# A change to a kernel

A Trainium2 kernel in raw Bass. Each change is traced through the code before it is run; then its result is given, and at the end why.

## The inputs

The reference program's inputs, by name, type and shape:

~~~text
x: float32 [8, 128, 256]
ctx_2048: float32 [8, 128, 256]
mask_BxS2_bk0: bool [8, 128]
g_xattn: float32 [2]
g_ffn: float32 [2]
L0_ffn_gate_w: float32 [256, 8]
L0_ffn_gate_b: float32 [8]
L0_ffn_w1: float32 [8, 256, 1024]
L0_ffn_b1: float32 [8, 1024]
L0_ffn_w2: float32 [8, 1024, 256]
L0_ffn_b2: float32 [8, 256]
L1_ffn_gate_w: float32 [64, 256]
L1_ffn_experts_w1: float32 [64, 176, 256]
L1_ffn_experts_w2: float32 [64, 256, 176]
L1_ffn_shared_gate_up: float32 [704, 256]
L1_ffn_shared_down: float32 [256, 352]
~~~

## The kernel

This version passes the check below. Parts that the changes do not touch are left out, as marked.

~~~python
import concourse.bass as bass
from concourse import mybir
from contextlib import ExitStack
F32 = mybir.dt.float32
F32R = mybir.dt.float32r
U8 = mybir.dt.uint8
ALU = mybir.AluOpType
ACT = mybir.ActivationFunctionType
AX_X = mybir.AxisListType.X
P = 128
B, S, D = 8, 128, 256
KD = D // P
TOK = B * S
HALF = TOK // 2
PAIRS = B // 2
E0, F0, TOP0 = 8, 1024, 2
E1, I1, TOP1, SH1 = 64, 176, 6, 352
EPS = 1e-5
NEG = -1e30
ROUNDS = 8
CH0 = F0 // P
EPR0 = E0 // ROUNDS
EPR1 = E1 // ROUNDS
CH1 = EPR1 * I1 // P
SHC = -(-SH1 // P)
SLOTS = CH1
CSLOTS = 4
SPAN0 = CH0 // 2
UNIT = (2, 2, 1, 1)
GROUPS_BEFORE = tuple(sum(B // u for u in UNIT[:n]) for n in range(4))
AHEAD = 3
COMB_AT = 3
STEPS0, STEPSH, STEPS1 = 2 * CH0 * ROUNDS, 2 * SHC, 2 * CH1 * ROUNDS
BASE_SH = STEPS0
BASE1 = STEPS0 + STEPSH
LAST = STEPS0 + STEPSH + STEPS1
WB_SH = CH0 * ROUNDS
WB1 = WB_SH + 2 * SHC
CREDIT = 2
def loads_before(layer, slot):
    if layer == 0:
        return 0
    return (ROUNDS if slot < CH0 else 0) + (1 if slot < 2 * SHC else 0)
def pieces(t):
    found, row = [], t * P
    while row < (t + 1) * P:
        expert = row // I1
        end = min((expert + 1) * I1, (t + 1) * P)
        found.append((expert, row - t * P, end - t * P))
        row = end
    return found
def spread_loads(slot, chunks):
    return sum(len(pieces(t)) for t in range(chunks) if t % CSLOTS == slot)
def flamingo_kernel(nc, x, ctx, ctx_t, mask, g_xattn, g_ffn, gate0, gate0_b, w0, b1, b2,
                    gate1, w1, w_shared, out):
    comb_rows = nc.dram_tensor("comb_rows", (2, E1, TOK), F32).ap()
    with ExitStack() as stack:
        def sb(name, shape, dt=F32):
            return stack.enter_context(nc.sbuf_tensor(name, shape, dt))
        def sem(name):
            return stack.enter_context(nc.semaphore(name))
        xs = sb("xs", [P, B, D])
        xn = sb("xn", [P, B, D])
        xn_t = sb("xn_t", [P, KD, TOK])
# ... lines 65 to 69 left out
        ident = sb("ident", [P, P])
# ... lines 71 to 83 left out
        gate_b_sb = sb("gate_b_sb", [E0, 1])
# ... lines 85 to 104 left out
        comb = sb("comb", [P, B, E1])
        comb_t = sb("comb_t", [E1, TOK])
        logit_t = comb_t[0:E0, :]
        comb_b = sb("comb_b", [P, CSLOTS, TOK])
# ... lines 109 to 111 left out
        ps_h = [stack.enter_context(nc.psum_tensor(f"ps_h{i}", [P, HALF], F32)) for i in range(2)]
        ps_a = [stack.enter_context(nc.psum_tensor(f"ps_a{i}", [P, HALF], F32)) for i in range(2)]
        ps_o = [stack.enter_context(nc.psum_tensor(f"ps_o{i}", [P, HALF], F32)) for i in range(4)]
        ps_r = [ps_o[2], ps_o[3], ps_h[0], ps_h[1], ps_a[0], ps_a[1], ps_o[2], ps_o[3]]
        ps_t = ps_h + ps_a
        def shared_banks(s):
            return ps_a if s == 1 else ps_h
        x_in = [sem(f"x_in{q}") for q in range(PAIRS)]
# ... lines 120 to 122 left out
        vec = sem("vec")
        gains_ready, moments_ready, rstd_ready, scale_ready, xn_ready = (
            sem(n) for n in ("gains_ready", "moments_ready", "rstd_ready", "scale_ready", "xn_ready"))
        xn_turned, xn_t_ready, xt_hi_ready = (sem(n) for n in ("xn_turned", "xn_t_ready", "xt_hi_ready"))
        xt_lo_ready = [sem("xt_lo_dve_ready"), sem("xt_lo_pool_ready")]
        score0_ready, max_ready, probs_ready, probs_turned, probs_t_ready, read0_ready = (
            sem(n) for n in ("score0_ready", "max_ready", "probs_ready", "probs_turned", "probs_t_ready", "read0_ready"))
        score1_done, score1_ready, read1_ready = (sem(n) for n in ("score1_done", "score1_ready", "read1_ready"))
        logits_done, shifted_ready, expo_ready, comb_ready, comb_turned, comb_t_ready, comb_out = (
            sem(n) for n in ("logits_done", "shifted_ready", "expo_ready", "comb_ready", "comb_turned", "comb_t_ready", "comb_out"))
# ... lines 133 to 135 left out
        up_done, linear_done, act_done, mult_done, hi_done, lo_done, down_done = (
            sem(n) for n in ("up_done", "linear_done", "act_done", "mult_done", "hi_done", "lo_done", "down_done"))
# ... lines 138 to 140 left out
        gated, logit_t_ready = sem("gated"), sem("logit_t_ready")
        first_turned, first_spread_dve, first_spread_act = (
            sem(n) for n in ("first_turned", "first_spread_dve", "first_spread_act"))
        block = stack.enter_context(nc.Block())
        @block.sync
        def _(sp):
            for q in range(PAIRS):
                sp.dma_start(xs[:, 2 * q:2 * q + 2, :], x[2 * q:2 * q + 2].rearrange("b s d -> s b d")).then_inc(x_in[q], 16)
            for q in range(PAIRS):
                sp.dma_start(ctx_tsb[:, 2 * q:2 * q + 2], ctx_t[:, 2 * q:2 * q + 2]).then_inc(ctx_t_in[q], 16)
            sp.dma_start(ctx_sb[:], ctx.rearrange("b s d -> s b d")).then_inc(ctx_in, 16)
            for dst, src in ((gate_sb[0][:], gate0), (gate_sb[1][:], gate1), (gate_b_sb[:], gate0_b.unsqueeze(1)),
                             (b1_sb[:], b1), (b2_sb[:], b2)):
                sp.dma_start(dst, src).then_inc(small_in, 16)
            def load_weights(block, t, split_no):
                if split_no is not None:
                    sp.wait_ge(w_split, split_no)
                sp.dma_start(stage[:, t, :], block).then_inc(w_in[t], 16)
            def spread0(i, part, steps_done):
                if steps_done is not None:
                    sp.wait_ge(mult_done, steps_done)
                sp.dma_start(comb_b[:, part, :], comb_rows[0, i].partition_broadcast(P)).then_inc(comb_in[part], 16)
            def spread1(i, t, steps_done):
                if steps_done is not None:
                    sp.wait_ge(mult_done, steps_done)
                for expert, first, end in pieces(t):
                    sp.dma_start(comb_b[first:end, t % CSLOTS, :],
                                 comb_rows1[i, expert].partition_broadcast(end - first)).then_inc(comb_in[t % CSLOTS], 16)
            def round0(i, first, last):
                for t in range(CH0):
                    if t % SPAN0 == 0 and not (first and t == 0):
                        spread0(i, t // SPAN0, None if first else
                                (i - 1) * (2 * CH0) + (2 * (t + SPAN0) + CREDIT))
                    if not last:
                        load_weights(w0_v[i + 1, t], t, i * CH0 + (t + 1))
                    elif t < 2 * SHC:
                        load_weights(w_shared[t], t, i * CH0 + (t + 1))
                    else:
                        load_weights(w1_v[0, t], t, i * CH0 + (t + 1))
            def round1(i, first, last):
                for t in range(CH1):
                    if t >= CSLOTS:
                        free = i * (2 * CH1) + (BASE1 + 2 * (t - CSLOTS + 1) + CREDIT)
                    elif first:
                        free = STEPS0 + CREDIT
                    else:
                        before = max(u for u in range(CH1) if u % CSLOTS == t)
                        free = (i - 1) * (2 * CH1) + (BASE1 + 2 * (before + 1) + CREDIT)
                    spread1(i, t, free)
                    if not last:
                        load_weights(w1_v[i + 1, t], t, i * CH1 + (WB1 + t + 1))
            w0_v = w0.rearrange("(i t) p n -> i t p n", t=CH0)
            w1_v = w1.rearrange("(i t) p n -> i t p n", t=CH1)
            comb_rows1 = comb_rows[1].rearrange("(i e) t -> i e t", e=EPR1)
            for t in range(CH0):
                load_weights(w0_v[0, t], t, None)
            for t in range(CH0, CH1):
                load_weights(w1_v[0, t], t, None)
            sp.wait_ge(comb_out, 16)
            round0(0, True, False)
            with sp.Fori(1, ROUNDS - 1) as i:
                round0(i, False, False)
            round0(ROUNDS - 1, False, True)
            for t in range(2 * SHC):
                load_weights(w1_v[0, t], t, WB_SH + t + 1)
            sp.wait_ge(comb_out, 32)
            round1(0, True, False)
            with sp.Fori(1, ROUNDS - 1) as i:
                round1(i, False, False)
            round1(ROUNDS - 1, False, True)
            for q in range(PAIRS):
                sp.wait_ge(out_ready, q + 1)
                sp.dma_start(out[2 * q:2 * q + 2].rearrange("b s d -> s b d"), xs[:, 2 * q:2 * q + 2, :]).then_inc(stored, 16)
            sp.wait_ge(stored, 16 * PAIRS)
        @block.gpsimd
        def _(pool):
            pool.memset(zero[:], 0.0).then_inc(const_ready, 1)
            pool.memset(ident[:], 0.0).then_inc(const_ready, 1)
            pool.memset(minus_half[:], -0.5).then_inc(const_ready, 1)
            pool.wait_ge(const_ready, 3)
# ... lines 221 to 234 left out
            def after_step(step):
                return step + 1 + CREDIT
            def lower_norm(n, q):
                pool.wait_ge(xt_hi_ready, PAIRS * n + q + 1)
                cols = slice(q * 2 * S, (q + 1) * 2 * S)
                pool.tensor_tensor(xt_lo[:, :, cols], xn_t[:, :, cols], xt_hi[:, :, cols].bitcast(F32),
                                   ALU.subtract).then_inc(xt_lo_ready[1], 1)
# ... lines 242 to 282 left out
        def _(pe):
            def turn_norm(n, q):
                for b in (2 * q, 2 * q + 1):
                    pe.wait_ge(xn_ready, (0, 1, 3)[n] * B + b + 1)
                    for k in range(KD):
                        m = nc.tensor.transpose(ps_t[q][:, k * 2 * S + (b % 2) * S:k * 2 * S + (b % 2 + 1) * S],
                                                xn[:, b, k * P:(k + 1) * P], ident[:])
                m.then_inc(xn_turned, 1)
            def three(dst, w, w_cols, moving, m_cols, start, stop):
                (hi_w, lo_w), (hi_m, lo_m) = w, moving
                nc.tensor.matmul(dst, w_cols(hi_w), m_cols(hi_m), start=start, stop=False)
                nc.tensor.matmul(dst, w_cols(hi_w), m_cols(lo_m), start=False, stop=False)
                return nc.tensor.matmul(dst, w_cols(lo_w), m_cols(hi_m), start=False, stop=stop)
            def up(dst, t, half, first_col):
                for k in range(KD):
                    m = three(dst, (w_hi, w_lo), lambda w: w[:, t, first_col + k * P:first_col + (k + 1) * P],
                              (xt_hi, xt_lo), lambda v: v[:, k, half * HALF:(half + 1) * HALF], k == 0, k == KD - 1)
                return m
            def down(t, half, start, stop):
                for d in range(KD):
                    m = three(ps_o[2 * d + half][:], (w_hi, w_lo), lambda w: w[:, t, D + d * P:D + (d + 1) * P],
                              (hid_hi, hid_lo), lambda v: v[:, half, :], start, stop)
                m.then_inc(down_done, 1)
            def up_step(half, t, step, block_no):
                if half == 0:
                    pe.wait_ge(w_split, block_no + 1)
                pe.wait_ge(act_done, step + 1)
                up(ps_h[half][:], t, half, 0).then_inc(up_done, 1)
            def round_steps(layer, i, last, begun=0):
                chunks = CH0 if layer == 0 else CH1
                base = 0 if layer == 0 else BASE1
                wbase = 0 if layer == 0 else WB1
                steps = 2 * chunks
                for s in range(steps):
                    ahead = s + 2
                    wrap = ahead >= steps
                    t, half = (ahead % steps) // 2, s % 2
                    if s >= begun and not (last and wrap):
                        up_step(half, t, i * steps + (base + ahead), i * chunks + (wbase + ahead // 2))
                    pe.wait_ge(lo_done, i * steps + (base + s + 1 + CREDIT))
                    down(s // 2, half, begun > 0 and s < 2, last and s >= steps - 2)
            def rounds(layer, first):
                with pe.Fori(first, ROUNDS - 1) as i:
                    round_steps(layer, i, False)
                round_steps(layer, ROUNDS - 1, True)
            def gate0_pair(q):
                pe.wait_ge(xn_t_ready, PAIRS + q + 1)
                for k in range(KD):
                    m = nc.tensor.matmul(ps_o[q // 2][0:E0, (q % 2) * 2 * S:(q % 2 + 1) * 2 * S], gate_sb[0][:, k, :],
                                         xn_t[:, k, q * 2 * S:(q + 1) * 2 * S], start=(k == 0), stop=(k == KD - 1))
                if q % 2:
                    m.then_inc(gated, 1)
            def turn_logits():
                pe.wait_ge(logit_t_ready, 2)
                for b in range(B):
                    m = nc.tensor.transpose(ps_o[2][:, b * E0:(b + 1) * E0], logit_t[:, b * S:(b + 1) * S],
                                            ident[0:E0, 0:E0])
                m.then_inc(logits_done, 1)
            def gate1_pair(q):
                pe.wait_ge(xn_t_ready, PAIRS * 2 + q + 1)
                for b in (2 * q, 2 * q + 1):
                    for k in range(KD):
                        m = nc.tensor.matmul(ps_o[0][:, b * E1:(b + 1) * E1], xn_t[:, k, b * S:(b + 1) * S],
                                             gate_sb[1][:, k, :], start=(k == 0), stop=(k == KD - 1))
                if q == PAIRS - 1:
                    m.then_inc(logits_done, 1)
            def score0(q):
                pe.wait_ge(ctx_t_in[q], 16)
                pe.wait_ge(xn_t_ready, q + 1)
                for b in (2 * q, 2 * q + 1):
                    for k in range(KD):
                        m = nc.tensor.matmul(ps_o[b // 4][:, (b % 4) * S:(b % 4 + 1) * S], xn_t[:, k, b * S:(b + 1) * S],
                                             ctx_tsb[:, b, k, :], start=(k == 0), stop=(k == KD - 1))
                if q % 2:
                    m.then_inc(score0_ready, 1)
            def turn_comb(layer, banks):
                experts = (E0, E1)[layer]
                pe.wait_ge(comb_ready, layer + 1)
                for b in range(B):
                    m = nc.tensor.transpose(banks[b // 4][0:experts, (b % 4) * S:(b % 4 + 1) * S],
                                            comb[:, b, 0:experts], ident[:])
                m.then_inc(comb_turned, 1)
# ... lines 365 to 393 left out
            for g in range(2):
# ... lines 395 to 401 left out
                for b in range(4 * g, 4 * g + 4):
                    nc.tensor.matmul(ps_t[b // 2][:, (b % 2) * D:(b % 2 + 1) * D], probs_t[:, b, :], ctx_sb[:, b, :],
                                     start=True, stop=True).then_inc(read0_ready, 1)
            pe.wait_ge(small_in, 16 * 5)
            turn_norm(1, 0)
            for q in range(1, PAIRS):
                turn_norm(1, q)
                gate0_pair(q - 1)
            gate0_pair(PAIRS - 1)
            for half in range(2):
                pe.wait_ge(xt_lo_ready[half], 2)
                up_step(half, 0, half, 0)
                if half == 0:
                    turn_logits()
            up_step(0, 1, 2, 1)
            pe.wait_ge(comb_ready, 1)
            for g in range(2):
                for b in range(4 * g, 4 * g + 4):
                    m = nc.tensor.matmul(ps_o[2 * g][:, (b % 4) * S:(b % 4 + 1) * S],
                                         comb[:, b, 0:1].broadcast_to([P, P]), ident[:], start=True, stop=True)
                m.then_inc(first_turned, 1)
                if g == 0:
                    turn_comb(0, (ps_o[1], ps_o[3]))
            up_step(1, 1, 3, 1)
            pe.wait_ge(first_spread_dve, 1)
            pe.wait_ge(first_spread_act, 1)
            pe.wait_ge(comb_t_ready, 2)
            round_steps(0, 0, False, begun=2)
            for d in range(KD):
# ... lines 431 to 446 left out
            for q in range(PAIRS):
                pe.wait_ge(xn_ready, 3 * B + q + 3)
                turn_norm(2, q)
                if q > 0:
                    gate1_pair(q - 1)
            gate1_pair(PAIRS - 1)
            for s in range(STEPSH):
                if s < 2:
                    pe.wait_ge(xt_lo_ready[s], 4)
# ... lines 456 to 458 left out
                if s >= 2:
                    pe.wait_ge(act_done, BASE_SH + before + 1 + CREDIT)
                up(shared_banks(s)[0][:], s // 2, s % 2, 0).then_inc(up_done, 1)
                if s % 2 == 0:
                    pe.wait_ge(w_split, WB_SH + SHC + s // 2 + 1)
                if s >= 2:
                    pe.wait_ge(mult_done, BASE_SH + before + 1 + CREDIT)
                up(shared_banks(s)[1][:], SHC + s // 2, s % 2, 0).then_inc(linear_done, 1)
                if s >= 1:
                    pe.wait_ge(lo_done, BASE_SH + s + CREDIT)
                    if s == 1:
                        pe.wait_ge(shifted_ready, 2)
                    down((s - 1) // 2, (s - 1) % 2, s < 3, False)
                if s == COMB_AT:
                    turn_comb(1, ps_a)
            pe.wait_ge(act_done, BASE1 + CREDIT)
            up_step(0, 0, BASE1, WB1)
            pe.wait_ge(mult_done, BASE1 + CREDIT)
# ... lines 477 to 482 left out
        def _(act):
            def norm(n, q):
                act.wait_ge(scale_ready, GROUPS_BEFORE[n] + q + 1)
                for b in range(UNIT[n] * q, UNIT[n] * (q + 1)):
                    nc.scalar.activation(xn[:, b, :], xs[:, b, :], ACT.Identity, bias=shift_n[:, b:b + 1],
                                         scale=rstd[:, b:b + 1]).then_inc(xn_ready, 1)
            def take_turned(n, q):
                act.wait_ge(xn_turned, PAIRS * n + q + 1)
                nc.scalar.activation(xn_t[:, :, q * 2 * S:(q + 1) * 2 * S],
                                     ps_t[q][:].rearrange("p (k t) -> p k t", k=KD), ACT.Copy).then_inc(xn_t_ready, 1)
            def upper_norm(n, q):
                act.wait_ge(xn_t_ready, PAIRS * n + q + 1)
                nc.scalar.activation(xt_hi[:, :, q * 2 * S:(q + 1) * 2 * S],
                                     xn_t[:, :, q * 2 * S:(q + 1) * 2 * S], ACT.Copy).then_inc(xt_hi_ready, 1)
            def exponent(layer):
                act.wait_ge(shifted_ready, layer + 1)
                n = B * (E0, E1)[layer]
                nc.scalar.activation(expo[:, 0:n], logit[:, 0:n], ACT.Exp).then_inc(expo_ready, 1)
            def take_comb(layer, banks):
                experts = (E0, E1)[layer]
                act.wait_ge(comb_turned, layer + 1)
                for g in range(2):
                    nc.scalar.activation(comb_t[0:experts, g * HALF:(g + 1) * HALF], banks[g][0:experts, :], ACT.Copy
                                         ).then_inc(comb_t_ready, 1)
                act.wait_ge(comb_t_ready, 2 * (layer + 1))
                act.dma_start(comb_rows[layer, 0:experts, :], comb_t[0:experts, :]).then_inc(comb_out, 16)
            def upper_half(half, step_no, hidden):
                act.wait_ge(mult_done, step_no + 1 + CREDIT)
                act.wait_ge(down_done, step_no + 1)
                nc.scalar.activation(hid_hi[:, half, :], hidden, ACT.Copy).then_inc(hi_done, 1)
            def activate(half, step_no, func, bias):
                act.wait_ge(up_done, step_no + 1)
                act.wait_ge(lo_done, step_no + 1)
                nc.scalar.activation(ps_a[half][:], ps_h[half][:], func, bias=bias).then_inc(act_done, 1)
            def step(half, step_no, func, bias):
                activate(half, step_no, func, bias)
                upper_half(half, step_no, ps_a[half][:])
            def shared_step(half, step_no, banks):
                act.wait_ge(up_done, step_no + 1)
                act.wait_ge(lo_done, step_no + 1)
                nc.scalar.activation(shared_act[:, half, :], banks[0][:], ACT.Silu).then_inc(act_done, 1)
                upper_half(half, step_no, shared_hid[:, half, :])
            def outputs(layer):
                for half in range(2):
                    act.wait_ge(down_done, (STEPS0, LAST)[layer] - 1 + half + CREDIT)
                    nc.scalar.activation(y_t[:, 0, half * HALF:(half + 1) * HALF], ps_o[half][:], ACT.Copy,
                                         scale=tanh_g[:, 2 + layer:3 + layer]).then_inc(y_ready_act, 1)
            act.dma_start(mask_sb[:], mask.partition_broadcast(P)).then_inc(mask_in, 16)
            act.dma_start(gains[:, 0:2], g_xattn.partition_broadcast(P)).then_inc(gains_in, 16)
            act.dma_start(gains[:, 2:4], g_ffn.partition_broadcast(P)).then_inc(gains_in, 16)
            nc.scalar.preload_act_table(ACT.Exp)
            norm(0, 0)
# ... lines 535 to 540 left out
            take_turned(0, 3)
            act.wait_ge(gains_in, 32)
            nc.scalar.activation(tanh_g[:], gains[:], ACT.Tanh).then_inc(gains_ready, 1)
            for g in range(2):
                act.wait_ge(max_ready, g + 1)
                for b in range(4 * g, 4 * g + 4):
                    nc.scalar.activation(probs[:, b, :], masked[:, b, :], ACT.Exp, bias=neg_max[:, b:b + 1],
                                         scale=float(D) ** -0.5, accum_out=row_sum[:, b:b + 1]).then_inc(probs_ready, 1)
                act.wait_ge(probs_turned, g + 1)
                nc.scalar.activation(probs_t[:, 4 * g:4 * g + 4, :].rearrange("p b s -> p (b s)"), ps_o[2 + g][:],
                                     ACT.Copy).then_inc(probs_t_ready, 1)
            norm(1, 0)
            for q in range(1, PAIRS):
                norm(1, q)
                take_turned(1, q - 1)
                if q > 1:
                    upper_norm(1, q - 2)
            take_turned(1, PAIRS - 1)
            upper_norm(1, PAIRS - 2)
            upper_norm(1, PAIRS - 1)
            act.wait_ge(small_in, 16 * 5)
            for half in range(2):
                act.wait_ge(gated, half + 1)
                nc.scalar.activation(logit_t[:, half * HALF:(half + 1) * HALF], ps_o[half][0:E0, :], ACT.Identity,
                                     bias=gate_b_sb[:]).then_inc(logit_t_ready, 1)
            exponent(0)
            nc.scalar.preload_act_table(ACT.Gelu_apprx_tanh)
            nc.scalar.activation(b1_round[:], b1_sb[:, 0:CH0], ACT.Copy).then_inc(bias_ready, 1)
            act.wait_ge(bias_ready, 1)
            for s in range(2):
                activate(s % 2, s, ACT.Gelu_apprx_tanh, b1_round[:, s // 2:s // 2 + 1])
            take_comb(0, (ps_o[1], ps_o[3]))
            act.wait_ge(first_turned, 2)
            nc.scalar.activation(comb_b[:, 0, HALF:TOK], ps_o[2][:], ACT.Copy).then_inc(first_spread_act, 1)
            for s in range(2):
                upper_half(s % 2, s, ps_a[s % 2][:])
            for s in range(2, 2 * CH0):
                step(s % 2, s, ACT.Gelu_apprx_tanh, b1_round[:, s // 2:s // 2 + 1])
            with act.Fori(1, ROUNDS) as i:
                nc.scalar.activation(b1_round[:], b1_sb[:, bass.ds(i * CH0, CH0)], ACT.Copy).then_inc(bias_ready, 1)
                act.wait_ge(bias_ready, i + 1)
                for s in range(2 * CH0):
                    step(s % 2, i * (2 * CH0) + s, ACT.Gelu_apprx_tanh, b1_round[:, s // 2:s // 2 + 1])
            nc.scalar.preload_act_table(ACT.Sigmoid)
            outputs(0)
            def weigh(b):
                act.wait_ge(score1_done, b + 1)
                if b >= 2:
                    act.wait_ge(read1_ready, b - 1)
                nc.scalar.activation(score1[:, b % 2, :], ps_o[b % 2][:], ACT.Sigmoid, scale=float(S) ** -0.5
                                     ).then_inc(score1_ready, 1)
# ... lines 592 to 609 left out
            weigh(7)
            for b in range(3, B):
                norm(3, b)
                if b >= 6:
                    take_turned(2, b - 6)
            take_turned(2, 2)
            upper_norm(2, 0)
            upper_norm(2, 1)
            take_turned(2, 3)
            upper_norm(2, 2)
            upper_norm(2, 3)
            nc.scalar.preload_act_table(ACT.Exp)
            exponent(1)
            for s in range(STEPSH):
                shared_step(s % 2, BASE_SH + s, shared_banks(s))
                if s == COMB_AT:
                    take_comb(1, ps_a)
            with act.Fori(0, ROUNDS) as i:
                for s in range(2 * CH1):
                    step(s % 2, i * (2 * CH1) + (BASE1 + s), ACT.Silu, 0.0)
            outputs(1)
        @block.vector
        def _(dve):
            count = [0]
            def link(ins):
                count[0] += 1
                ins.then_inc(vec, 1)
                dve.wait_ge(vec, count[0])
            def mark(ins):
                count[0] += 1
                ins.then_inc(vec, 1)
                return count[0]
            def layernorm(n, new_rows, lag):
                unit, groups = UNIT[n], B // UNIT[n]
                rows, stat, moment = {}, {}, {}
                def renew(q):
                    rows[q] = new_rows(q)
                def statistics(q):
                    if rows[q] is not None:
                        dve.wait_ge(vec, rows[q])
                    for b in range(unit * q, unit * (q + 1)):
                        m = nc.vector.bn_stats(stats[:, b, :], xs[:, b, :])
                    stat[q] = mark(m)
                def aggregate(q):
                    dve.wait_ge(vec, stat[q])
                    for b in range(unit * q, unit * (q + 1)):
                        m = nc.vector.bn_aggr(mean_var[:, b, :], stats[:, b, :])
                    moment[q] = mark(m)
                def moments(q):
                    part = slice(unit * q, unit * (q + 1))
                    dve.wait_ge(vec, moment[q])
                    nc.vector.tensor_scalar(mean_var[:, part, 1], mean_var[:, part, 1], EPS, None, ALU.add)
                    nc.vector.tensor_scalar(mean_var[:, part, 0], mean_var[:, part, 0], -1.0, None, ALU.mult
                                            ).then_inc(moments_ready, 1)
                if lag:
                    for q in range(groups + 1):
                        if q < groups:
                            renew(q)
                        if q > 0:
                            aggregate(q - 1)
                        if q < groups:
                            statistics(q)
                        if q > 0:
                            moments(q - 1)
                else:
                    for q in range(groups):
                        renew(q)
                        statistics(q)
                        aggregate(q)
                        moments(q)
            def over(v, n):
                return v.unsqueeze(2).broadcast_to([P, B, n])
            def routed(v, layer):
                return v[:, 0:B * (E0, E1)[layer]].rearrange("p (b e) -> p b e", b=B)
            def lower_norm(n):
                for q in range(PAIRS // 2):
                    dve.wait_ge(xt_hi_ready, PAIRS * n + q + 1)
                    cols = slice(q * 2 * S, (q + 1) * 2 * S)
                    nc.vector.tensor_tensor(xt_lo[:, :, cols], xn_t[:, :, cols], xt_hi[:, :, cols].bitcast(F32),
                                            ALU.subtract).then_inc(xt_lo_ready[0], 1)
            def shift(layer, bank):
                experts = (E0, E1)[layer]
                lg, raw = routed(logit, layer), routed(bank, layer)
                dve.wait_ge(logits_done, layer + 1)
                link(nc.vector.tensor_reduce(row_max[:], raw, AX_X, ALU.max))
                nc.vector.tensor_tensor(lg, raw, over(row_max[:], experts), ALU.subtract).then_inc(shifted_ready, 1)
            def probabilities(layer):
                experts = (E0, E1)[layer]
                ex = routed(expo, layer)
                dve.wait_ge(expo_ready, layer + 1)
                link(nc.vector.tensor_reduce(row_sum[:], ex, AX_X, ALU.add))
                link(nc.vector.reciprocal(row_inv[:], row_sum[:]))
                link(nc.vector.tensor_tensor(pext[layer][:, :, 0:experts], ex, over(row_inv[:], experts), ALU.mult))
            def largest(layer):
                experts, top = ((E0, TOP0), (E1, TOP1))[layer]
                for b in range(B):
                    m = nc.vector.max(top8[:, b, :], pext[layer][:, b, 0:experts])
                link(m)
                link(nc.vector.memset(top8[:, :, top:8], -1.0))
            def take_out(layer):
                for b in range(B):
                    m = nc.vector.match_replace(prep[layer][:, b, :], top8[:, b, :], pext[layer][:, b, :], 0.0)
                link(m)
            def combine(layer):
                experts, top = ((E0, TOP0), (E1, TOP1))[layer]
                ex = routed(expo, layer)
                link(nc.vector.tensor_reduce(row_sum[:], top8[:, :, 0:top], AX_X, ALU.add))
                link(nc.vector.reciprocal(row_inv[:], row_sum[:]))
                link(nc.vector.tensor_tensor(ex, pext[layer][:, :, 0:experts], prep[layer][:, :, 0:experts], ALU.subtract))
                nc.vector.tensor_tensor(comb[:, :, 0:experts], ex, over(row_inv[:], experts), ALU.mult
                                        ).then_inc(comb_ready, 1)
            def lower(half, step_no, hidden):
                dve.wait_ge(hi_done, step_no + 1)
                nc.vector.tensor_tensor(hid_lo[:, half, :], hidden, hid_hi[:, half, :].bitcast(F32),
                                        ALU.subtract).then_inc(lo_done, 1)
            def step(half, step_no, slot, loads):
                dve.wait_ge(act_done, step_no + 1 + CREDIT)
                if loads is not None:
                    dve.wait_ge(comb_in[slot], loads)
                nc.vector.tensor_tensor(ps_a[half][:], ps_a[half][:], comb_b[:, slot, half * HALF:(half + 1) * HALF],
                                        ALU.mult).then_inc(mult_done, 1)
                lower(half, step_no, ps_a[half][:])
            def shared_step(half, step_no, linear_no, banks):
                dve.wait_ge(act_done, step_no + 1 + CREDIT)
                dve.wait_ge(linear_done, linear_no + 1)
                nc.vector.tensor_tensor(shared_hid[:, half, :], banks[1][:], shared_act[:, half, :], ALU.mult
                                        ).then_inc(mult_done, 1)
                lower(half, step_no, shared_hid[:, half, :])
            def outputs(layer):
                for half in range(2):
                    dve.wait_ge(down_done, (STEPS0, LAST)[layer] - 1 + half + CREDIT)
                    nc.vector.tensor_scalar(y_t[:, 1, half * HALF:(half + 1) * HALF], ps_o[2 + half][:],
                                            tanh_g[:, 2 + layer:3 + layer], None, ALU.mult).then_inc(y_ready_dve, 1)
            def loaded(q):
                dve.wait_ge(x_in[q], 16)
                return None
# ... lines 746 to 757 left out
            def add_read1(b):
                dve.wait_ge(read1_ready, b + 1)
                return mark(nc.vector.scalar_tensor_tensor(xs[:, b, :], ps_r[b][:, 0:D],
                                                           tanh_g[:, 1:2], xs[:, b, :], ALU.mult, ALU.add))
            def add_output0(b):
                dve.wait_ge(y_turned, b // 2 + 1)
                return nc.vector.tensor_tensor(xs[:, b, :], ps_t[b // 2][:, (b % 2) * D:(b % 2 + 1) * D], xs[:, b, :],
                                               ALU.add)
            def add_output1(q):
                dve.wait_ge(y_turned, PAIRS + q + 1)
                pair = xs[:, 2 * q:2 * q + 2, :].rearrange("p b d -> p (b d)")
                return nc.vector.tensor_tensor(pair, ps_t[q][:], pair, ALU.add)
# ... lines 770 to 773 left out
            layernorm(0, loaded, lag=False)
            dve.wait_ge(mask_in, 16)
            link(nc.vector.tensor_reduce(valid_u8[:], mask_sb[:], AX_X, ALU.max))
            for g in range(2):
                dve.wait_ge(score0_ready, g + 1)
                part = masked[:, 4 * g:4 * g + 4, :]
                link(nc.vector.copy_predicated(part, mask_sb[:, 4 * g:4 * g + 4, :],
                                               ps_o[g][:].rearrange("p (b s) -> p b s", b=4)))
                link(nc.vector.tensor_reduce(row_max[:, 4 * g:4 * g + 4], part, AX_X, ALU.max))
                nc.vector.tensor_scalar(neg_max[:, 4 * g:4 * g + 4], row_max[:, 4 * g:4 * g + 4], -float(D) ** -0.5, None,
                                        ALU.mult).then_inc(max_ready, 1)
            dve.wait_ge(gains_ready, 1)
            layernorm(1, add_read0, lag=True)
            lower_norm(0)
            shift(0, ps_o[2])
            probabilities(0)
            largest(0)
            take_out(0)
            combine(0)
            dve.wait_ge(first_turned, 1)
            nc.vector.tensor_copy(comb_b[:, 0, 0:HALF], ps_o[0][:]).then_inc(first_spread_dve, 1)
            dve.wait_ge(first_spread_dve, 1)
            for s in range(2 * CH0):
                if s == 1:
                    dve.wait_ge(first_spread_act, 1)
                step(s % 2, s, s // 2 // SPAN0, 16 if s == 2 * SPAN0 else None)
            with dve.Fori(1, ROUNDS) as i:
# ... lines 801 to 803 left out
            outputs(0)
            layernorm(2, lambda b: mark(add_output0(b)), lag=True)
            layernorm(3, add_read1, lag=False)
            lower_norm(1)
            shift(1, ps_o[0])
            probabilities(1)
            shared_step(0, BASE_SH, 0, shared_banks(0))
            largest(1)
            shared_step(1, BASE_SH + 1, 1, shared_banks(1))
            take_out(1)
            shared_step(0, BASE_SH + 2, 2, shared_banks(2))
            combine(1)
            for s in range(3, STEPSH):
                shared_step(s % 2, BASE_SH + s, s, shared_banks(s))
            with dve.Fori(0, ROUNDS) as i:
                for s in range(2 * CH1):
                    chunk, slot = s // 2, s // 2 % CSLOTS
                    layer0 = (ROUNDS - 1, ROUNDS, 0, 0)[slot]
                    loads = (i * (16 * spread_loads(slot, CH1)) + 16 * (layer0 + spread_loads(slot, chunk + 1))
                             if s % 2 == 0 else None)
                    step(s % 2, i * (2 * CH1) + (BASE1 + s), slot, loads)
# ... lines 825 to 827 left out
def kernel(**inputs):
# ... lines 829 to 832 left out
    def up_layout(rows):
        return rows.reshape(-1, P, KD, P).transpose(0, 3, 2, 1).reshape(-1, P, D)
    def padded(rows):
        return np.concatenate([rows, np.zeros((SHC * P - rows.shape[0], rows.shape[1]), rows.dtype)])
# ... lines 837 to 859 left out
    for name, v in arrays.items():
        arrays[name] = v = np.ascontiguousarray(v)
        args[name] = nc.dram_tensor(f"in_{name}", v.shape, mybir.dt.from_np(v.dtype), kind="ExternalInput").ap()
    out = nc.dram_tensor("out_x", (B, S, D), F32, kind="ExternalOutput").ap()
# ... lines 864 to 867 left out
~~~

## The check

Each version is built for the chip and then run in the instruction-level simulator with its race detector on. The run must end, and the outputs must be finite and agree with the reference within bounds. A version can fail by a data race, a semaphore race, a deadlock, NaN or inf, wrong values, a read of memory that it has not written, or a refusal by the build. The simulator fills memory that was never written with NaN and refuses most reads of bytes that still belong to an earlier tile.

## Change 1, to the kernel above

~~~diff
--- before.py
+++ after.py
@@ -123,7 +123,8 @@
         vec = sem("vec")
         gains_ready, moments_ready, rstd_ready, scale_ready, xn_ready = (
             sem(n) for n in ("gains_ready", "moments_ready", "rstd_ready", "scale_ready", "xn_ready"))
-        xn_turned, xn_t_ready, xt_hi_ready = (sem(n) for n in ("xn_turned", "xn_t_ready", "xt_hi_ready"))
+        xn_turned, xt_hi_ready = sem("xn_turned"), sem("xt_hi_ready")
+        xn_t_ready_act, xn_t_ready_dve = sem("xn_t_ready_act"), sem("xn_t_ready_dve")
         xt_lo_ready = [sem("xt_lo_dve_ready"), sem("xt_lo_pool_ready")]
         score0_ready, max_ready, probs_ready, probs_turned, probs_t_ready, read0_ready = (
             sem(n) for n in ("score0_ready", "max_ready", "probs_ready", "probs_turned", "probs_t_ready", "read0_ready"))
@@ -141,6 +142,11 @@
         gated, logit_t_ready = sem("gated"), sem("logit_t_ready")
         first_turned, first_spread_dve, first_spread_act = (
             sem(n) for n in ("first_turned", "first_spread_dve", "first_spread_act"))
+        def wait_turned(engine, n, q):
+            if n == 0 or q < PAIRS // 2:
+                engine.wait_ge(xn_t_ready_act, (0, PAIRS, PAIRS + PAIRS // 2)[n] + q + 1)
+            else:
+                engine.wait_ge(xn_t_ready_dve, PAIRS // 2 * (n - 2) + q + 1)
         block = stack.enter_context(nc.Block())
         @block.sync
         def _(sp):
@@ -186,9 +192,15 @@
                     else:
                         before = max(u for u in range(CH1) if u % CSLOTS == t)
                         free = (i - 1) * (2 * CH1) + (BASE1 + 2 * (before + 1) + CREDIT)
-                    spread1(i, t, free)
+                    if not (first and t == 0):
+                        spread1(i, t, free)
                     if not last:
                         load_weights(w1_v[i + 1, t], t, i * CH1 + (WB1 + t + 1))
+            def send_comb(layer):
+                experts = (E0, E1)[layer]
+                sp.wait_ge(comb_t_ready, 2 * (layer + 1))
+                sp.dma_start(comb_rows[layer, 0:experts, :], comb_t[0:experts, :]).then_inc(comb_out, 16)
+                sp.wait_ge(comb_out, 16 * (layer + 1))
             w0_v = w0.rearrange("(i t) p n -> i t p n", t=CH0)
             w1_v = w1.rearrange("(i t) p n -> i t p n", t=CH1)
             comb_rows1 = comb_rows[1].rearrange("(i e) t -> i e t", e=EPR1)
@@ -196,14 +208,14 @@
                 load_weights(w0_v[0, t], t, None)
             for t in range(CH0, CH1):
                 load_weights(w1_v[0, t], t, None)
-            sp.wait_ge(comb_out, 16)
+            send_comb(0)
             round0(0, True, False)
             with sp.Fori(1, ROUNDS - 1) as i:
                 round0(i, False, False)
             round0(ROUNDS - 1, False, True)
             for t in range(2 * SHC):
                 load_weights(w1_v[0, t], t, WB_SH + t + 1)
-            sp.wait_ge(comb_out, 32)
+            send_comb(1)
             round1(0, True, False)
             with sp.Fori(1, ROUNDS - 1) as i:
                 round1(i, False, False)
@@ -326,7 +338,7 @@
                     round_steps(layer, i, False)
                 round_steps(layer, ROUNDS - 1, True)
             def gate0_pair(q):
-                pe.wait_ge(xn_t_ready, PAIRS + q + 1)
+                wait_turned(pe, 1, q)
                 for k in range(KD):
                     m = nc.tensor.matmul(ps_o[q // 2][0:E0, (q % 2) * 2 * S:(q % 2 + 1) * 2 * S], gate_sb[0][:, k, :],
                                          xn_t[:, k, q * 2 * S:(q + 1) * 2 * S], start=(k == 0), stop=(k == KD - 1))
@@ -339,7 +351,7 @@
                                             ident[0:E0, 0:E0])
                 m.then_inc(logits_done, 1)
             def gate1_pair(q):
-                pe.wait_ge(xn_t_ready, PAIRS * 2 + q + 1)
+                wait_turned(pe, 2, q)
                 for b in (2 * q, 2 * q + 1):
                     for k in range(KD):
                         m = nc.tensor.matmul(ps_o[0][:, b * E1:(b + 1) * E1], xn_t[:, k, b * S:(b + 1) * S],
@@ -348,13 +360,19 @@
                     m.then_inc(logits_done, 1)
             def score0(q):
                 pe.wait_ge(ctx_t_in[q], 16)
-                pe.wait_ge(xn_t_ready, q + 1)
+                wait_turned(pe, 0, q)
                 for b in (2 * q, 2 * q + 1):
                     for k in range(KD):
                         m = nc.tensor.matmul(ps_o[b // 4][:, (b % 4) * S:(b % 4 + 1) * S], xn_t[:, k, b * S:(b + 1) * S],
                                              ctx_tsb[:, b, k, :], start=(k == 0), stop=(k == KD - 1))
                 if q % 2:
                     m.then_inc(score0_ready, 1)
+            def turn_first(layer, half, bank):
+                pe.wait_ge(comb_ready, layer + 1)
+                for b in range(4 * half, 4 * half + 4):
+                    m = nc.tensor.matmul(bank[:, (b % 4) * S:(b % 4 + 1) * S], comb[:, b, 0:1].broadcast_to([P, P]),
+                                         ident[:], start=True, stop=True)
+                m.then_inc(first_turned, 1)
             def turn_comb(layer, banks):
                 experts = (E0, E1)[layer]
                 pe.wait_ge(comb_ready, layer + 1)
@@ -408,20 +426,14 @@
                 turn_norm(1, q)
                 gate0_pair(q - 1)
             gate0_pair(PAIRS - 1)
+            turn_logits()
             for half in range(2):
                 pe.wait_ge(xt_lo_ready[half], 2)
                 up_step(half, 0, half, 0)
-                if half == 0:
-                    turn_logits()
             up_step(0, 1, 2, 1)
-            pe.wait_ge(comb_ready, 1)
-            for g in range(2):
-                for b in range(4 * g, 4 * g + 4):
-                    m = nc.tensor.matmul(ps_o[2 * g][:, (b % 4) * S:(b % 4 + 1) * S],
-                                         comb[:, b, 0:1].broadcast_to([P, P]), ident[:], start=True, stop=True)
-                m.then_inc(first_turned, 1)
-                if g == 0:
-                    turn_comb(0, (ps_o[1], ps_o[3]))
+            turn_first(0, 0, ps_o[0])
+            turn_comb(0, (ps_o[1], ps_o[3]))
+            turn_first(0, 1, ps_o[2])
             up_step(1, 1, 3, 1)
             pe.wait_ge(first_spread_dve, 1)
             pe.wait_ge(first_spread_act, 1)
@@ -447,9 +459,9 @@
             for q in range(PAIRS):
                 pe.wait_ge(xn_ready, 3 * B + q + 3)
                 turn_norm(2, q)
-                if q > 0:
+                if q in (1, 2):
                     gate1_pair(q - 1)
-            gate1_pair(PAIRS - 1)
+            gate1_pair(2)
             for s in range(STEPSH):
                 if s < 2:
                     pe.wait_ge(xt_lo_ready[s], 4)
@@ -464,13 +476,20 @@
                 if s >= 2:
                     pe.wait_ge(mult_done, BASE_SH + before + 1 + CREDIT)
                 up(shared_banks(s)[1][:], SHC + s // 2, s % 2, 0).then_inc(linear_done, 1)
+                if s == 0:
+                    gate1_pair(3)
+                if s == 5:
+                    pe.wait_ge(first_spread_dve, 2)
+                    pe.wait_ge(first_spread_act, 2)
+                    turn_comb(1, ps_a)
                 if s >= 1:
                     pe.wait_ge(lo_done, BASE_SH + s + CREDIT)
                     if s == 1:
                         pe.wait_ge(shifted_ready, 2)
                     down((s - 1) // 2, (s - 1) % 2, s < 3, False)
-                if s == COMB_AT:
-                    turn_comb(1, ps_a)
+                if s == 4:
+                    for half in range(2):
+                        turn_first(1, half, ps_a[half])
             pe.wait_ge(act_done, BASE1 + CREDIT)
             up_step(0, 0, BASE1, WB1)
             pe.wait_ge(mult_done, BASE1 + CREDIT)
@@ -489,11 +508,18 @@
             def take_turned(n, q):
                 act.wait_ge(xn_turned, PAIRS * n + q + 1)
                 nc.scalar.activation(xn_t[:, :, q * 2 * S:(q + 1) * 2 * S],
-                                     ps_t[q][:].rearrange("p (k t) -> p k t", k=KD), ACT.Copy).then_inc(xn_t_ready, 1)
+                                     ps_t[q][:].rearrange("p (k t) -> p k t", k=KD), ACT.Copy).then_inc(xn_t_ready_act, 1)
             def upper_norm(n, q):
-                act.wait_ge(xn_t_ready, PAIRS * n + q + 1)
+                wait_turned(act, n, q)
                 nc.scalar.activation(xt_hi[:, :, q * 2 * S:(q + 1) * 2 * S],
                                      xn_t[:, :, q * 2 * S:(q + 1) * 2 * S], ACT.Copy).then_inc(xt_hi_ready, 1)
+            def take_logits(half):
+                act.wait_ge(gated, half + 1)
+                nc.scalar.activation(logit_t[:, half * HALF:(half + 1) * HALF], ps_o[half][0:E0, :], ACT.Identity,
+                                     bias=gate_b_sb[:]).then_inc(logit_t_ready, 1)
+            def spread_first(layer, bank):
+                act.wait_ge(first_turned, 2 * layer + 2)
+                nc.scalar.activation(comb_b[:, 0, HALF:TOK], bank[:], ACT.Copy).then_inc(first_spread_act, 1)
             def exponent(layer):
                 act.wait_ge(shifted_ready, layer + 1)
                 n = B * (E0, E1)[layer]
@@ -504,8 +530,6 @@
                 for g in range(2):
                     nc.scalar.activation(comb_t[0:experts, g * HALF:(g + 1) * HALF], banks[g][0:experts, :], ACT.Copy
                                          ).then_inc(comb_t_ready, 1)
-                act.wait_ge(comb_t_ready, 2 * (layer + 1))
-                act.dma_start(comb_rows[layer, 0:experts, :], comb_t[0:experts, :]).then_inc(comb_out, 16)
             def upper_half(half, step_no, hidden):
                 act.wait_ge(mult_done, step_no + 1 + CREDIT)
                 act.wait_ge(down_done, step_no + 1)
@@ -550,19 +574,18 @@
                 nc.scalar.activation(probs_t[:, 4 * g:4 * g + 4, :].rearrange("p b s -> p (b s)"), ps_o[2 + g][:],
                                      ACT.Copy).then_inc(probs_t_ready, 1)
             norm(1, 0)
-            for q in range(1, PAIRS):
-                norm(1, q)
-                take_turned(1, q - 1)
-                if q > 1:
-                    upper_norm(1, q - 2)
-            take_turned(1, PAIRS - 1)
-            upper_norm(1, PAIRS - 2)
-            upper_norm(1, PAIRS - 1)
+            take_turned(1, 0)
+            norm(1, 1)
+            take_turned(1, 1)
+            norm(1, 2)
+            norm(1, 3)
+            upper_norm(1, 0)
+            upper_norm(1, 1)
             act.wait_ge(small_in, 16 * 5)
-            for half in range(2):
-                act.wait_ge(gated, half + 1)
-                nc.scalar.activation(logit_t[:, half * HALF:(half + 1) * HALF], ps_o[half][0:E0, :], ACT.Identity,
-                                     bias=gate_b_sb[:]).then_inc(logit_t_ready, 1)
+            take_logits(0)
+            upper_norm(1, 2)
+            upper_norm(1, 3)
+            take_logits(1)
             exponent(0)
             nc.scalar.preload_act_table(ACT.Gelu_apprx_tanh)
             nc.scalar.activation(b1_round[:], b1_sb[:, 0:CH0], ACT.Copy).then_inc(bias_ready, 1)
@@ -570,10 +593,9 @@
             for s in range(2):
                 activate(s % 2, s, ACT.Gelu_apprx_tanh, b1_round[:, s // 2:s // 2 + 1])
             take_comb(0, (ps_o[1], ps_o[3]))
-            act.wait_ge(first_turned, 2)
-            nc.scalar.activation(comb_b[:, 0, HALF:TOK], ps_o[2][:], ACT.Copy).then_inc(first_spread_act, 1)
-            for s in range(2):
-                upper_half(s % 2, s, ps_a[s % 2][:])
+            upper_half(0, 0, ps_a[0][:])
+            spread_first(0, ps_o[2])
+            upper_half(1, 1, ps_a[1][:])
             for s in range(2, 2 * CH0):
                 step(s % 2, s, ACT.Gelu_apprx_tanh, b1_round[:, s // 2:s // 2 + 1])
             with act.Fori(1, ROUNDS) as i:
@@ -610,20 +632,22 @@
             weigh(7)
             for b in range(3, B):
                 norm(3, b)
-                if b >= 6:
-                    take_turned(2, b - 6)
-            take_turned(2, 2)
-            upper_norm(2, 0)
-            upper_norm(2, 1)
-            take_turned(2, 3)
-            upper_norm(2, 2)
-            upper_norm(2, 3)
-            nc.scalar.preload_act_table(ACT.Exp)
-            exponent(1)
+                if b == 5:
+                    take_turned(2, 0)
+                    take_turned(2, 1)
+                if b == 6:
+                    upper_norm(2, 0)
+            for q in range(1, PAIRS):
+                upper_norm(2, q)
+            nc.scalar.preload_act_table(ACT.Silu)
             for s in range(STEPSH):
                 shared_step(s % 2, BASE_SH + s, shared_banks(s))
-                if s == COMB_AT:
-                    take_comb(1, ps_a)
+                if s == 1:
+                    exponent(1)
+                    nc.scalar.preload_act_table(ACT.Silu)
+                if s == 4:
+                    spread_first(1, ps_a[1])
+            take_comb(1, ps_a)
             with act.Fori(0, ROUNDS) as i:
                 for s in range(2 * CH1):
                     step(s % 2, i * (2 * CH1) + (BASE1 + s), ACT.Silu, 0.0)
@@ -681,10 +705,14 @@
                 return v.unsqueeze(2).broadcast_to([P, B, n])
             def routed(v, layer):
                 return v[:, 0:B * (E0, E1)[layer]].rearrange("p (b e) -> p b e", b=B)
-            def lower_norm(n):
-                for q in range(PAIRS // 2):
-                    dve.wait_ge(xt_hi_ready, PAIRS * n + q + 1)
-                    cols = slice(q * 2 * S, (q + 1) * 2 * S)
+            def take_turned(n):
+                for q in range(PAIRS // 2, PAIRS):
+                    dve.wait_ge(xn_turned, PAIRS * n + q + 1)
+                    nc.vector.tensor_copy(xn_t[:, :, q * 2 * S:(q + 1) * 2 * S],
+                                          ps_t[q][:].rearrange("p (k t) -> p k t", k=KD)).then_inc(xn_t_ready_dve, 1)
+                    low = q - PAIRS // 2
+                    dve.wait_ge(xt_hi_ready, PAIRS * (n - 1) + low + 1)
+                    cols = slice(low * 2 * S, (low + 1) * 2 * S)
                     nc.vector.tensor_tensor(xt_lo[:, :, cols], xn_t[:, :, cols], xt_hi[:, :, cols].bitcast(F32),
                                             ALU.subtract).then_inc(xt_lo_ready[0], 1)
             def shift(layer, bank):
@@ -710,6 +738,9 @@
                 for b in range(B):
                     m = nc.vector.match_replace(prep[layer][:, b, :], top8[:, b, :], pext[layer][:, b, :], 0.0)
                 link(m)
+            def spread_first(layer, bank):
+                dve.wait_ge(first_turned, 2 * layer + 1)
+                nc.vector.tensor_copy(comb_b[:, 0, 0:HALF], bank[:]).then_inc(first_spread_dve, 1)
             def combine(layer):
                 experts, top = ((E0, TOP0), (E1, TOP1))[layer]
                 ex = routed(expo, layer)
@@ -784,14 +815,13 @@
                                         ALU.mult).then_inc(max_ready, 1)
             dve.wait_ge(gains_ready, 1)
             layernorm(1, add_read0, lag=True)
-            lower_norm(0)
+            take_turned(1)
             shift(0, ps_o[2])
             probabilities(0)
             largest(0)
             take_out(0)
             combine(0)
-            dve.wait_ge(first_turned, 1)
-            nc.vector.tensor_copy(comb_b[:, 0, 0:HALF], ps_o[0][:]).then_inc(first_spread_dve, 1)
+            spread_first(0, ps_o[0])
             dve.wait_ge(first_spread_dve, 1)
             for s in range(2 * CH0):
                 if s == 1:
@@ -804,21 +834,25 @@
             outputs(0)
             layernorm(2, lambda b: mark(add_output0(b)), lag=True)
             layernorm(3, add_read1, lag=False)
-            lower_norm(1)
+            take_turned(2)
+            shared_step(0, BASE_SH, 0, shared_banks(0))
             shift(1, ps_o[0])
+            shared_step(1, BASE_SH + 1, 1, shared_banks(1))
             probabilities(1)
-            shared_step(0, BASE_SH, 0, shared_banks(0))
             largest(1)
-            shared_step(1, BASE_SH + 1, 1, shared_banks(1))
+            shared_step(0, BASE_SH + 2, 2, shared_banks(2))
             take_out(1)
-            shared_step(0, BASE_SH + 2, 2, shared_banks(2))
+            shared_step(1, BASE_SH + 3, 3, shared_banks(3))
             combine(1)
-            for s in range(3, STEPSH):
-                shared_step(s % 2, BASE_SH + s, s, shared_banks(s))
+            shared_step(0, BASE_SH + 4, 4, shared_banks(4))
+            spread_first(1, ps_a[0])
+            shared_step(1, BASE_SH + 5, 5, shared_banks(5))
+            dve.wait_ge(first_spread_dve, 2)
+            dve.wait_ge(first_spread_act, 2)
             with dve.Fori(0, ROUNDS) as i:
                 for s in range(2 * CH1):
                     chunk, slot = s // 2, s // 2 % CSLOTS
-                    layer0 = (ROUNDS - 1, ROUNDS, 0, 0)[slot]
+                    layer0 = (ROUNDS - 2, ROUNDS, 0, 0)[slot]
                     loads = (i * (16 * spread_loads(slot, CH1)) + 16 * (layer0 + spread_loads(slot, chunk + 1))
                              if s % 2 == 0 else None)
                     step(s % 2, i * (2 * CH1) + (BASE1 + s), slot, loads)
~~~

### Trace

1. Hunks in order.
   - `xn_t_ready` splits into `xn_t_ready_act` and `xn_t_ready_dve`, and `wait_turned` picks between them.
   - SP: `spread1(0, 0)` is skipped. `send_comb` takes the `comb_rows` DMA over from ACT.
   - PE: the gate and score waits go through `wait_turned`. `turn_first` is factored out, `turn_logits` moves ahead of the up steps, and `gate1_pair(3)` moves to s == 0. At layer 1, `turn_first` runs at s == 4 and `turn_comb` at s == 5, both in `ps_a`.
   - ACT: takes only q = 0, 1 for n = 1, 2. `take_logits` and `spread_first` are new, `exponent(1)` follows shared step 1, and `take_comb(1)` follows the shared loop.
   - DVE: `take_turned(n)` copies q = 2, 3 and makes `xt_lo` for q = 0, 1. `shift(1)` and its successors interleave differently with the shared steps. `spread_first(1)` is new, and `layer0[0]` goes from 7 to 6.

2. Counts of the split semaphore. ACT increments 4 times at n=0, 2 at n=1 and 2 at n=2. `(0, PAIRS, PAIRS + PAIRS // 2)[n] + q + 1` gives 1..4, then 5, 6, then 7, 8. DVE: `PAIRS // 2 * (n - 2) + q + 1` gives 1, 2 for n=1 and 3, 4 for n=2. Each wait names exactly its own copy.

3. Can n=1 deadlock? ACT runs norm 0, take 0, norm 1, take 1, norm 2, norm 3, upper 0, upper 1. PE runs turn 0, turn 1, gate 0, turn 2, gate 1, turn 3, gate 2, gate 3. PE gate 1 needs ACT take 1, which needs turn 1: available. DVE finishes `layernorm(1)`, waits `xn_turned` 7, copies q=2, waits `xt_hi_ready` 1 (upper 0), then waits `xn_turned` 8. Turn 3 needs only norm 3 and ACT's takes. `take_logits(0)` needs `gated` 1, from gate 1. Upper 2 and 3 need DVE counts 1 and 2. Every wait has a producer that does not stand behind it.

4. Banks at n=1. DVE reads `ps_t[2]` = `ps_a[0]` and `ps_t[3]` = `ps_a[1]`. The next writer is ACT's `activate`, which follows `upper_norm(1, 3)` and so DVE count 2. `ps_h[0]` is rewritten by PE after `xt_lo_ready[0]` reaches 2, which follows ACT's upper 1 and its takes. The early `turn_logits` writes `ps_o[2]` after `logit_t_ready` 2. ACT's earlier `ps_o[2]` read into `probs_t` precedes those increments on the strict FIFO and is also awaited by the read0 path. DVE may read PSUM, and the fp32 copy into SBUF is a legal form.

5. Start of layer 0. ACT runs `take_comb(0)`, then `upper_half(0, 0)` waiting `mult_done` 3. DVE's `spread_first(0)` needs `first_turned` 1, and its step 0 then multiplies; `lower` waits `hi_done` 1. DVE waits `first_spread_act` only at s == 1, and ACT issues that copy right after `upper_half(0, 0)`. `first_turned` 2 comes from PE without any wait on ACT's half. No cycle.

6. `send_comb(0)`: SP waits `comb_t_ready` 2, sends, waits 16. ACT's removed self-wait only guarded its own DMA. Could `take_comb(1)` overwrite `comb_t` under the first DMA? SP's `wait_ge(comb_out, 16)` precedes every `spread0`, whose `comb_in` feeds DVE's multiplies, and ACT waits `mult_done`; the DMA has ended. `send_comb(1)` waits 4 and then 32; only SP adds to `comb_out`.

7. n=2 order. ACT does norm 3, 4, 5, take 0, take 1, norm 6, upper 0, norm 7, upper 1, 2, 3. PE turn 1 needs `xn_ready` 3B+4: norm 3. Turn 2 needs 3B+6: norm 5. Gate 0 and 1 need the ACT takes; turn 3 needs 3B+8: norm 7. DVE copies q=2 at `xn_turned` 11, waits `xt_hi_ready` 5, copies q=3 at 12, waits 6. PE gate 2 waits DVE count 3. All progress. Overwriting `xn_t` and `xt_hi` follows `xn_turned`, behind PE's layer 0 matmuls.

8. Shared loop, STEPSH = 6. At s=0 PE waits `xt_lo_ready[0]` 4 and writes `ps_h`; ACT has drained those banks. Then gate 3 (DVE count 4) fills `ps_o[0]` and `logits_done` becomes 2. At s=1 `xt_lo_ready[1]` 4 implies upper 3, so DVE has drained `ps_a`. Does `down(0)` overwrite logits? `pe.wait_ge(shifted_ready, 2)` closes it. DVE does step 0, then `shift(1)`, neither of which needs `down(0)`.
   ACT step 1 waits `down_done` BASE_SH+2, met by layer 0 plus credits. `exponent(1)` follows; DVE reaches `probabilities(1)` after step 1, whose `hi_done` ACT gave before the exponent.

9. PE at s=4: up needs step 3's activation and multiply, DVE does step 3 before `combine(1)`, and then `down(3)`. `turn_first` waits `comb_ready` 2. `ps_a` was last used by shared step 1, whose `lo_done` PE has seen. At s=5 up needs step 4; DVE does step 4 after combine, then `spread_first(1, ps_a[0])` with `first_turned` 3; ACT does step 4, then its spread with 4. Only then does `turn_comb(1, ps_a)` run, behind both spread waits. ACT and DVE read different banks. ACT's step 5 needs `down_done` for step 3 only, and `take_comb(1)` follows.
   Is `ps_a[0]` safe for ACT's BASE1 activation? ACT itself reads it first, and DVE's read is ordered through `comb_turned`.

10. Preloaded slot 0. `pieces(0)` is one piece: expert 0, rows 0..127, so the matmul of `comb[:, b, 0:1]` against `ident` yields the right row on all partitions. CH1 = 11. Layer 0 loads slot 0 seven times, so i=0, chunk 0 waits 16·(6+1) = 112, met. Chunk 4 has two pieces: 16·(6+3) = 144, nine DMAs, exact. The last round keeps the same offset. Old readers of slot 0 end before `comb_ready` 2. DVE waits both spreads at 2 before the loop, and SP's chunk 4 DMA waits `mult_done` BASE1+2+CREDIT.

11. SP places `send_comb(1)` after loads gated by `w_split`; the unseen `split` lines cannot be judged here, but these loads stood there before and ACT's DMA merely moved after them. PE's first layer 1 step needs the weights, not `comb_out`. The Exp work sits between Silu preloads; per the Trainium skill's ScalarE page a load before each activation that needs one is placed by the compiler, so values hold.

12. Weighing: no fault found. The riskiest access is `turn_comb(1, ps_a)` over banks both engines copy from, closed by `pe.wait_ge(first_spread_dve, 2)` and `pe.wait_ge(first_spread_act, 2)`. Remaining doubt is in omitted buffer declarations. The forecast is a pass.

Verdict before the run: it passes the check (chance of passing: 87 in 100).

### Result

The version failed with a data race.

~~~text
RaceCondition: Single-core race (core 0)
WRITE(ps_a0) without proper synchronization with prior op READ(ps_a0) which is Activation instruction #357, but this WRITE is only synchronized with Activation instructions through #355.
Prior Instruction I-3310 : ACT Activation wait:S[comb_turned]>=2 out=[dt.float32@comb_t_set:[[1024, 64], [1, 512]]] in=[dt.float32@ps_a0_set:[[512, 64], [1, 512]], 0, 1, 0] func=ActivationFunctionType.Copy  update:S[comb_t_ready]++1
Current Instruction I-3323 : ACT Activation wait:S[lo_done]>=R[Activation_tmp_3319] out=[dt.float32@ps_a0_set:[[512, 128], [1, 512]]] in=[dt.float32@ps_h0_set:[[512, 128], [1, 512]], 0, 1, 0] func=ActivationFunctionType.Silu  update:S[act_done]++1
~~~

## Trying a fix

The message sets the read of `ps_a0` by activation #357, the first copy of `take_comb(1, ps_a)`, against the first layer 1 `activate`, which writes that bank with Silu. ACT is synchronized only through #355, so program order on one engine does not cover the pair. The write's `lo_done` wait, BASE1 + 1, with CREDIT counted is met by shared step 4, before the copy. The change removed `act.wait_ge(comb_t_ready, 2 * (layer + 1))` along with the DMA; that wait also proved both bank reads finished. SP now waits, but nothing carries it to ACT. Count 4 is needed after the second copy, before the loop. This also covers `ps_a[1]`, whose second copy has the same slip. Layer 0 needs none: PE waits `comb_t_ready` 2 before rewriting its `ps_o` banks.

~~~diff
--- before.py
+++ after.py
@@ -649,4 +649,5 @@
                     spread_first(1, ps_a[1])
             take_comb(1, ps_a)
+            act.wait_ge(comb_t_ready, 4)
             with act.Fori(0, ROUNDS) as i:
                 for s in range(2 * CH1):
~~~

Each `take_comb` adds two increments, so 4 means that both layer 1 copies have completed, and both `ps_a` banks are free before the loop writes them. Only ACT's own earlier instructions feed the count, so the wait cannot deadlock, and no later increment exceeds it. DVE's `ps_a[0]` read and ACT's `ps_a[1]` spread already precede `comb_turned` 2 through PE. The remaining risk is a later fault in layer 1, such as the slot 0 count, which recounts correctly. Chance of passing: 89 in 100.

The patched version passed the check.

The pass bears out that completion of the first copy was the missing order, and the check found no second fault. The patch cures the fault; the version was not run on a chip. It holds ACT's first layer 1 activation until both copies have completed, while the `comb_rows` DMA stays on SP. The try is wrong that the second copy, of `ps_a[1]`, has the same slip and that count 4 is needed. Before `activate` writes that bank, ACT's `upper_half` of step BASE1 waits `mult_done` BASE1 + 1 + CREDIT. DVE gives that count only after the loop's first activation, which stands behind both copies, has raised `act_done`. The message counts ACT's instructions in order ("through #355"), so this chain covers the second copy, and by that reading a wait for 3 would do; no run tried it.

## Why change 1 failed

The rule comes from the message: between these two ScalarE activations the write must be synchronised with the earlier read, even on the same engine. Before the change, `take_comb`'s own wait supplied that.

For a chip, the Trainium skill's PSUM page calls the ScalarE queue strict FIFO, but its ScalarE page says back-to-back ACTIVATEs overlap by about 93 ns. The second copy also stands between the read and the write, and nothing was run on a chip, so harm there is not shown.

The trace in hindsight. Step 9 reached the exact access and closed it wrongly: "ACT itself reads it first, and DVE's read is ordered through `comb_turned`". The half about DVE holds. The half about ACT takes issue order on one queue for completion order.

Step 6 made the same slip earlier: "ACT's removed self-wait only guarded its own DMA". That wait also held back every later ACT instruction until both copies had finished.

Listing the waiters on `comb_t_ready` at 4 would have shown SP alone among the printed lines, while `activate` waits only `up_done` and `lo_done`. The kernel's self-waits elsewhere, such as `act.wait_ge(bias_ready, 1)` and `link`, also hinted that same-engine order was not being taken for granted. Step 12 then ranked another access as riskiest.

To carry over. When a change in raw Bass removes an engine's wait on its own semaphore, list every later write by that engine to what the awaited instructions read, and every later access by it to what they wrote. For each one off TensorE, find an explicit drain of that engine or a remaining wait, direct or through another engine, whose count includes those instructions or later compute instructions of that engine.
